# A change to a kernel

A Trainium2 kernel in raw Bass. Each change is traced through the code before it is run; then its result is given, and at the end why.

## The inputs

From the reference program:

~~~python
kernel_name = 'mk_macaron_d2_jaxref_r4_e5dcd2'
~~~

The reference program's inputs, by name, type and shape:

~~~text
L0_attn_x: float32 [4, 1024, 256]
L0_attn_Wq: float32 [256, 256]
L0_attn_Wk: float32 [256, 256]
L0_attn_Wv: float32 [256, 256]
L0_ffn_w_gate: float32 [16, 256]
L0_ffn_w1_e: float32 [16, 128, 256]
L0_ffn_w3_e: float32 [16, 128, 256]
L0_ffn_w2_e: float32 [16, 256, 128]
L0_ffn_w1_s: float32 [256, 256]
L0_ffn_w3_s: float32 [256, 256]
L0_ffn_w2_s: float32 [256, 256]
L1_attn_Wq: float32 [256, 256]
L1_attn_Wk: float32 [256, 256]
L1_attn_Wv: float32 [256, 256]
L1_attn_Wo: float32 [256, 256]
L1_attn_rel: float32 [16, 129]
L1_attn_ln_gamma: float32 [256]
L1_attn_ln_beta: float32 [256]
L1_ffn_weight: float32 [256, 256]
L1_ffn_bias: float32 [256]
~~~

## The kernel

This version passes the check below. Parts that the changes do not touch are left out, as marked.

~~~python
import numpy as np
import concourse.bass as bass
from concourse import mybir
from contextlib import ExitStack
F32 = mybir.dt.float32
F32R = mybir.dt.float32r
BF16 = mybir.dt.bfloat16
U32 = mybir.dt.uint32
ALU = mybir.AluOpType
ACT = mybir.ActivationFunctionType
AXIS = mybir.AxisListType
P = 128
BATCH, SEQ, D = 4, 1024, 256
KD = D // P
BT = SEQ // P
NT = BATCH * BT
CT = 4
CH = CT * P
NCH = NT // CT
E, F = 16, 128
# ... lines 21 to 24 left out
HG = 4
# ... lines 26 to 29 left out
BANK = 512
# ... lines 31 to 38 left out
class Sem:
    def __init__(self, handle):
        self.handle, self.value = handle, 0
    def on(self, instruction, by=1):
        self.value += by
        instruction.then_inc(self.handle, by)
        return self, self.value
    def dma(self, instruction):
        return self.on(instruction, 16)
class Waiter:
    def __init__(self, engine):
        self.engine, self.seen = engine, {}
    def wait(self, *marks):
        for sem, value in marks:
            if self.seen.get(sem, 0) < value:
                self.engine.wait_ge(sem.handle, value)
                self.seen[sem] = value
class Bank:
    def __init__(self, ap):
        self.ap, self.free = ap, []
def macaron(nc, x_d, wg_d, w1_d, w3_d, w2_d, aq_d, ak_d, av_d, fw_d, fb_d, lq_d, lk_d, lv_d, lo_d,
# ... lines 60 to 62 left out
    def sb(stack, name, shape, dt=F32):
        uid[0] += 1
        return stack.enter_context(nc.sbuf_tensor(f"{name}_{uid[0]}", shape, dt))
    sems = {}
    def S(name):
        if name not in sems:
            sems[name] = Sem(ctx.enter_context(nc.semaphore(name)))
        return sems[name]
    pe_i, act_i, dve_i, pool_i, sp_i = nc.tensor, nc.scalar, nc.vector, nc.gpsimd, nc.sync
    PE, ACTE, DVE, POOL, SP = (Waiter(e) for e in (pe_i, act_i, dve_i, pool_i, sp_i))
    with ctx:
        psum = ctx.enter_context(nc.psum_tensor("psum", [P, 8, BANK], F32))
# ... lines 75 to 80 left out
        X = sb(ctx, "x", [P, NT, D])
        ident = sb(ctx, "ident", [P, P])
# ... lines 83 to 86 left out
        POOL.wait(z)
        z = S("const").on(pool_i.affine_select(out=ident[:, :], in_=ident[:, :], compare_op=ALU.not_equal,
                                               fill=1.0, base=0, pattern=[[-1, P]], channel_multiplier=1))
        POOL.wait(z)
        ident_ok = S("const").on(pool_i.tensor_copy(identb[:, :], ident[:, :]))
        PE.wait(ident_ok)
        def split(stack, name, shape):
            return sb(stack, name + "_hi", shape, F32R), sb(stack, name + "_lo", shape, F32R)
        def split_weight(stage, hi, lo, loaded):
            ACTE.wait(loaded)
            m = S("w_hi").on(act_i.activation(hi, stage, ACT.Copy))
            POOL.wait(m, loaded)
            return S("w_lo").on(pool_i.tensor_tensor(lo, stage, hi.bitcast(F32), ALU.subtract))
        def three(out, a, b, first, last, ai, bi):
            (ah, al), (bh, bl) = a, b
            pe_i.matmul(out, ai(ah), bi(bh), start=first, stop=False)
            pe_i.matmul(out, ai(ah), bi(bl), start=False, stop=False)
            return pe_i.matmul(out, ai(al), bi(bh), start=False, stop=last)
        class Norm:
# ... lines 106 to 115 left out
            def moments(self, src, after=()):
# ... lines 117 to 125 left out
                ACTE.wait(m)
# ... lines 127 to 140 left out
            def go(self, src, dst, after=()):
                yield from self.moments(src, after)
                yield from self.rstd()
                for t in range(self.n):
                    m = S("ln").on(dve_i.tensor_scalar(dst[:, t, :], src[:, t, :], self.mv[:, t, 0:1],
                                                       self.r2[:, t:t + 1], ALU.subtract, ALU.mult))
                self.done = m
                yield
        def turn(src, dst, bank_of, ready, free):
            PE.wait(ready)
            for k in range(KD):
                bank = bank_of()
                PE.wait(*bank.free)
                for t in range(CT):
                    ins = pe_i.transpose(bank.ap[:, t * P:(t + 1) * P], src[:, t, k * P:(k + 1) * P], ident[:, :])
                m = S("turned").on(ins)
                ACTE.wait(m, *free)
                hi = S("xt_hi").on(act_i.activation(dst[0][:, k, :], bank.ap, ACT.Copy))
                DVE.wait(hi)
                m = S("xt_lo").on(dve_i.tensor_tensor(dst[1][:, k, :], bank.ap, dst[0][:, k, :].bitcast(F32),
                                                      ALU.subtract))
                bank.free = [hi, m]
                yield
            turn.done = m
            turn.read = S("turned"), S("turned").value
        def run(gen):
            for _ in gen:
                pass
        def moe(name, ready):
            with ExitStack() as st:
                banks = [Bank(psum[:, i, :]) for i in range(6)]
                outs = [Bank(psum[:, i, :]) for i in range(6, 8)]
# ... lines 173 to 180 left out
                xt = [split(st, f"xt{i}", [P, KD, CH]) for i in range(2)]
                ct = [sb(st, f"ct{i}", [3 * E, CH], BF16) for i in range(2)]
                xn = sb(st, "xn", [P, CT, D])
                norm = Norm(st, CT)
# ... lines 185 to 188 left out
                score = sb(st, "score", [P, CT, E])
# ... lines 190 to 203 left out
                parts = sb(st, "parts", [P, CT, 3 * E], BF16)
# ... lines 205 to 214 left out
                def load(src, dst, key):
# ... lines 216 to 220 left out
                    SP.wait(*stage_free[i])
# ... lines 222 to 230 left out
                ACTE.wait(z)
                POOL.wait(z)
# ... lines 233 to 239 left out
                POOL.wait(z)
                for part in range(3):
# ... lines 242 to 244 left out
                    POOL.wait(z)
                z = S("zero_dve").on(dve_i.memset(lower[:, :, :], 1.0))
                z2 = S("zero_dve").on(dve_i.memset(glower[:, :, :], 1.0))
                POOL.wait(z, z2)
# ... lines 249 to 272 left out
                def prepare(c):
# ... lines 274 to 286 left out
                    ACTE.wait(m)
# ... lines 288 to 344 left out
                    ACTE.wait(m, *ct_read[i])
# ... lines 346 to 349 left out
                ORDER = list(range(E, NX)) + list(range(E))
                sg_free, h_free, hs_free = [[], []], [[], []], [[], []]
                pending = {}
                def up(n):
# ... lines 354 to 372 left out
                    ACTE.wait(gm, *sg_free[j])
# ... lines 374 to 383 left out
                    ACTE.wait(m, *hs_free[j])
                    hi = S("h_hi").on(act_i.activation(hs[j][0][:, :], h[j][:, :], ACT.Copy))
                    POOL.wait(hi, *hs_free[j])
                    lo = S("h_lo").on(pool_i.tensor_tensor(hs[j][1][:, :], h[j][:, :],
# ... lines 388 to 390 left out
                def down(n):
                    c, e, j, hi, lo = pending.pop(n)
                    first, last = e == ORDER[0], e == ORDER[-1]
                    PE.wait(hi, w_ready["2", e // 2])
                    if first:
                        PE.wait(*outs[0].free, *outs[1].free)
# ... lines 397 to 404 left out
                    if last:
                        ACTE.wait(m, *ot_free)
# ... lines 407 to 411 left out
                def finish(c):
                    PE.wait(done_of[c])
                    for t2 in range(CT // 2):
# ... lines 415 to 422 left out
                        dst = X[:, c * CT + 2 * t2:c * CT + 2 * t2 + 2, :].rearrange("p t d -> p (t d)")
# ... lines 424 to 434 left out
                for n in range(NCH * NX):
# ... lines 436 to 445 left out
                    next(prep, None)
# ... lines 447 to 450 left out
                    if place < 3:
                        next(prep, None)
# ... lines 453 to 455 left out
                return [[finished[(b + 1) * BT // CT - 1]] for b in range(BATCH)]
        def attention_wide(ready):
            with ExitStack() as st:
                stage = sb(st, "stage", [P, KD, D])
                wq, wk, wv = (split(st, n, [P, KD, D]) for n in ("wq", "wk", "wv"))
                free = []
                for src, dst in ((aq_d, wq), (ak_d, wk), (av_d, wv)):
                    SP.wait(*free)
                    m = S("w_in0").dma(sp_i.dma_start(stage[:, :, :], src.rearrange("(k p) o -> p k o", p=P)))
                    m = split_weight(stage[:, :, :], dst[0][:, :, :], dst[1][:, :, :], m)
                    free = [m]
                PE.wait(m)
# ... lines 468 to 519 stand in the diff
                                for k in range(KD):
# ... lines 521 to 596 stand in the diff
                self.amax, self.scale, self.inv = (sb(stack, s, [P, self.nb]) for s in ("amax", "scale", "inv"))
                self.v, self.e, self.a, self.b, self.shift = (sb(stack, s, [P, self.nb, BLK]) for s in (
                    "scaled", "power", "even", "odd", "shift"))
                self.out = self.v
            def go(self, src, after, factor=None, free=()):
                blocks = src.rearrange("p (b k) -> p b k", k=BLK)
# ... lines 603 to 610 left out
                dv(dve_i.tensor_reduce(self.amax[:, :], blocks, AXIS.X, ALU.max, apply_absolute_value=True))
                yield
                if factor is not None:
                    factor = factor[:, :].unsqueeze(2).to_broadcast([P, self.n, D // BLK])
                    dv(dve_i.tensor_tensor(rows(self.amax), rows(self.amax), factor, ALU.mult))
                dv(dve_i.tensor_scalar(self.scale[:, :], self.amax[:, :], 1.0 / FP6_MAX, 1e-30, ALU.mult, ALU.max))
                m = dv(dve_i.reciprocal(self.inv[:, :], self.scale[:, :]))
# ... lines 618 to 630 left out
                ACTE.wait(power)
                m = S("shift").on(act_i.activation(shift, e, ACT.Copy, scale=ROUND_ODD))
                POOL.wait(m, scaled)
                m = S("odd").on(pool_i.tensor_tensor(b, shift, v, ALU.add))
                POOL.wait(m)
# ... lines 636 to 650 left out
        def take_turns(gens, width, apart, beside):
            waiting, active, rounds = list(gens), [], apart
            while waiting or active:
                if waiting and len(active) < width and rounds >= apart:
                    active.append(waiting.pop(0))
# ... lines 656 to 660 left out
        def fp6_linear(ready, beside=None):
            with ExitStack() as st:
                WIDTH = 3
# ... lines 664 to 676 left out
                flat = lambda a: a[:, :, :].rearrange("p t d -> p (t d)")
                w_in = S("w_in0").dma(sp_i.dma_start(wraw[:, :, :], fw_d.rearrange("(k p) i -> p k i", p=P)))
                mb = S("w_in1").dma(sp_i.dma_start(hbias[:, :], fb_d.unsqueeze(0).to_broadcast([P, D])))
                POOL.wait(mb)
                hb_ok = S("hb").on(pool_i.tensor_scalar(hbias[:, :], hbias[:, :], 0.5, None, ALU.mult))
                POOL.wait(hb_ok)
                wt_ok = []
                def weights():
                    yield from quant_w.go(flat(wraw), [w_in])
                    PE.wait(quant_w.done)
                    wd = quant_w.out[:, :, :].rearrange("p (o b) k -> p o (b k)", o=KD)
                    for k in range(KD):
# ... lines 689 to 693 left out
                        ACTE.wait(m)
                        hi = S("xt_hi").on(act_i.activation(wt[0][:, k, :], bank.ap[:, 0:D], ACT.Copy))
                        yield
                        DVE.wait(hi)
# ... lines 698 to 701 left out
                done = {}
                xm_free, out_free, xt_free = ([[] for _ in range(WIDTH)] for _ in range(3))
                def chunk(c):
                    i = c % WIDTH
                    norm, quant, xm, xt = norms[i], quants[i], xms[i], xts[i]
                    xc = X[:, c * CT:(c + 1) * CT, :]
                    yield from norm.moments(xc, ready[c * CT // BT])
                    ACTE.wait(norm.centre_ok, *xm_free[i])
                    for t in range(CT):
                        xm_ok = S("centred").on(act_i.activation(xm[:, t, :], xc[:, t, :], ACT.Identity,
                                                                 bias=norm.minus_mean[:, t:t + 1]))
                    POOL.wait(xm_ok, norm.centre_ok)
# ... lines 714 to 719 left out
                    PE.wait(quant.done)
                    turned = []
                    for k in range(KD):
# ... lines 723 to 728 left out
                        ACTE.wait(m, *xt_free[i])
                        hi = S("xt_hi").on(act_i.activation(xt[0][:, k, :], bank.ap, ACT.Copy))
# ... lines 731 to 733 left out
                    for k, (bank, hi) in enumerate(turned):
                        DVE.wait(hi, *xt_free[i])
                        lo = S("xt_lo").on(dve_i.tensor_tensor(xt[1][:, k, :], bank.ap, xt[0][:, k, :].bitcast(F32),
# ... lines 737 to 754 left out
                    for t2, (bank, m) in enumerate(product):
                        DVE.wait(m, biased)
                        dst = X[:, c * CT + 2 * t2:c * CT + 2 * t2 + 2, :].rearrange("p t d -> p (t d)")
# ... lines 758 to 766 left out
        class HeadTables:
# ... lines 768 to 775 left out
            def fill(self, stack, next_bank):
# ... lines 777 to 782 left out
                flat = lambda a: a[:, :, :].rearrange("p h n -> p (h n)")
                m = S("line0").on(pool_i.memset(line[:, :], MASKED))
                POOL.wait(m)
                z = S("line0").on(pool_i.memset(line[:, P + REL:RL], 0.0))
                SP.wait(z)
# ... lines 788 to 792 left out
                POOL.wait(m)
                m = S("line0").on(pool_i.tensor_copy(far[:, :], line[:, P - 1 + REL:P + REL]))
                POOL.wait(m)
                m = S("line0").on(pool_i.tensor_scalar(line[:, P - 1:P + REL], line[:, P - 1:P + REL], far[:, 0:1],
                                                       None, ALU.subtract))
                SP.wait(m)
                rel_out = S("rel_out").dma(sp_i.dma_start(self.rel_scr, line[:, :]))
                z = S("line0").on(pool_i.memset(flip[:, :], 0.0))
                POOL.wait(z)
# ... lines 802 to 806 left out
                for n, (src, dst) in enumerate(zip((lq_d, lk_d, lv_d), self.qkv)):
                    i = n % 2
                    SP.wait(*stage_free[i])
# ... lines 810 to 814 left out
                SP.wait(rel_out)
                PE.wait(flip_ok)
                full_free, left_free, ins_of = [], [], {}
                def fetch(h2):
                    i = (h2 // 2 + 1) % 2
                    SP.wait(*stage_free[i])
# ... lines 821 to 824 left out
                for h2 in range(0, HEADS, 2):
# ... lines 826 to 832 left out
                    ACTE.wait(m, *full_free)
# ... lines 834 to 842 left out
                    turned = S("flipped").on(ins)
                    now = full
                    for part in range(3):
                        ACTE.wait(m)
                        m = S("band").on(act_i.activation(self.band[:, part, h2:h2 + 2, :], now[:, :, :], ACT.Copy))
                        if part < 2:
                            POOL.wait(m)
# ... lines 850 to 853 left out
                        if part == 1:
                            ACTE.wait(turned)
# ... lines 856 to 861 left out
        def attention_heads(ready, tables):
            with ExitStack() as st:
                qk_scr = nc.dram_tensor("qk_scr", (2, 2, 3, D, SEQ), BF16, kind="Internal").ap()
# ... lines 865 to 868 left out
                NR = 3
# ... lines 870 to 872 left out
                NPT = 3 * HG
                pt = [sb(st, f"pt{i}", [P, BANK]) for i in range(NPT)]
                xn = sb(st, "xn", [P, CT, D])
                norm = Norm(st, CT)
                xt = split(st, "xt", [P, KD, CH])
                parts = [sb(st, f"part{i}", [P, KD, CH], BF16) for i in range(3)]
# ... lines 879 to 882 left out
                m3 = [sb(st, f"m3{i}", [P, HG * BT, 3]) for i in range(2)]
                mm = [sb(st, f"mm{i}", [P, HG * BT]) for i in range(2)]
                mt = sb(st, "mt", [HG * BT, P])
                mparts = sb(st, "mparts", [HG * BT, 3, P], BF16)
                ys = sb(st, "ys", [P, SEQ])
                rden = sb(st, "rden", [P, CT, HG])
                yt = sb(st, "yt", [P, BT, D])
                yd = sb(st, "yd", [P, KD, CH])
                y_banks = [Bank(psum[:, c, :]) for c in range(SEQ // BANK)]
                st_banks = [Bank(psum[:, 2 + i, :]) for i in range(3)]
                mx_banks = [Bank(psum[:, 5 + i, :]) for i in range(3)]
                at = {"st": 0, "mx": 0, "pt": 0}
# ... lines 895 to 897 left out
                def next_mx():
                    at["mx"] += 1
                    return mx_banks[(at["mx"] - 1) % 3]
                for y in y_banks:
                    y.free = [S("zero_dve").on(dve_i.memset(y.ap, 0.0))]
                for i in range(NR):
                    z = S("zero_dve").on(dve_i.memset(ks[i][KS_ROWS:KS_ROWS + MROWS, :, :], 1.0))
# ... lines 905 to 911 stand in the diff
                    par = b % 2
                    for c in range(SEQ // CH):
                        ch = slice(c * CH, (c + 1) * CH)
                        tile0 = b * BT + c * CT
                        xc = X[:, tile0:tile0 + CT, :]
                        for _ in norm.go(xc, xn, list(ready[b]) + xn_free):
                            yield
                        POOL.wait(norm.done)
                        added = S("y0").on(pool_i.tensor_tensor(xc, xc, xn[:, :, :], ALU.add))
                        x_added[b] = added
                        for _ in norm.go(xn, xn, [norm.done, added]):
                            yield
                        PE.wait(norm.done)
                        for k in range(KD):
                            bank = next_mx()
                            PE.wait(*bank.free)
                            for t in range(CT):
                                ins = pe_i.transpose(bank.ap[:, t * P:(t + 1) * P], xn[:, t, k * P:(k + 1) * P],
                                                     ident[:, :])
                            m = S("turned").on(ins)
                            xn_free[:] = [m]
                            ACTE.wait(m, *xt_free)
                            hi = S("xt_hi").on(act_i.activation(xt[0][:, k, :], bank.ap, ACT.Identity,
                                                                bias=gb[:, 1, k:k + 1], scale=gb[:, 0, k:k + 1]))
                            ACTE.wait(*rest_free)
                            full = S("xt_hi").on(act_i.activation(rest[:, :], bank.ap, ACT.Identity,
                                                                  bias=gb[:, 1, k:k + 1], scale=gb[:, 0, k:k + 1]))
                            bank.free = [full]
                            POOL.wait(full, *xt_free)
                            lo = S("xt_lo").on(pool_i.tensor_tensor(xt[1][:, k, :], rest[:, :],
                                                                    xt[0][:, k, :].bitcast(F32), ALU.subtract))
                            rest_free[:] = [lo]
                            yield
                        PE.wait(lo)
                        for n, (w, scale) in enumerate(((wq, DH ** -0.5), (wk, 1.0))):
                            for o in range(KD):
                                bank = next_mx()
                                PE.wait(*bank.free)
                                for k in range(KD):
# ... lines 951 to 957 stand in the diff
                                    out=rest[:, :], in0=bank.ap, scalar=scale, in1=parts[0][:, o, :],
                                    op0=ALU.mult, op1=ALU.subtract))
# ... lines 960 to 976 stand in the diff
                            for t in range(2):
                                tt = 2 * t2 + t
                                for k in range(KD):
                                    ins = three(bank.ap[:, t * D:(t + 1) * D], xt, wv, k == 0, k == KD - 1,
                                                lambda a: a[:, k, tt * P:(tt + 1) * P], lambda a: a[:, k, :])
                            m = S("proj").on(ins)
                            xt_free[:] = [m]
                            ACTE.wait(m, *v1_free[par])
                            t0 = c * CT + 2 * t2
                            m = S("v1").on(act_i.activation(
                                v1[par][:, t0:t0 + 2, :, 0:DH],
                                bank.ap.rearrange("p (t h d) -> p t h d", t=2, d=DH), ACT.Copy))
                            bank.free = [m]
                            v1_ok[b] = m
                            yield
                x_added = {}
                qs_free = [[] for _ in range(NR)]
                loaded = {}
                def load(u):
                    b, g = divmod(u, NHG)
                    par, r = b % 2, u % NR
                    SP.wait(scr_ok[b, 0], scr_ok[b, 1], *qs_free[r])
                    for s, pair in enumerate(SLOTS):
                        for n, (dst, part) in enumerate(zip((qs[r], ks[r]), pair)):
                            src = qk_scr[par, n, part, g * HG * DH:(g + 1) * HG * DH, :]
                            m = S(f"stack_in{r}").dma(sp_i.dma_start(
                                dst[s * DH:(s + 1) * DH, :, :], src.rearrange("(h d) s -> d h s", d=DH)))
                    loaded[u] = m
                    scr_free[par] = [m] + [x for x in scr_free[par] if x[0] is not m[0]]
                m_ok = {}
                m3_free = [[], []]
                mparts_free = []
                def maxima(u):
                    r, i2 = u % NR, u % 2
                    g = u % NHG
                    POOL.wait(*m3_free[i2])
# ... lines 1013 to 1015 left out
                    for h in range(HG):
                        for i in (x for pair in zip(range(BT - 1, -1, -1), range(BT // 2)) for x in pair):
                            col = h * BT + i
# ... lines 1019 to 1021 left out
                            cut = min(far, BANK) if w > BANK else 0
                            lhs = qs[r][0:KS_ROWS, h, i * P:(i + 1) * P]
                            if cut:
                                bank = next_mx()
                                PE.wait(*bank.free)
                                m = S("smax").on(pe_i.matmul(bank.ap[:, 0:cut], lhs, ks[r][0:KS_ROWS, h, 0:cut],
                                                             start=True, stop=True))
                                DVE.wait(m)
                                m = S("rmax").on(dve_i.tensor_reduce(m3[i2][:, col, 0:1], bank.ap[:, 0:cut],
                                                                     AXIS.X, ALU.max))
# ... lines 1032 to 1035 left out
                            m = S("smax").on(pe_i.matmul(bank.ap[:, 0:n], lhs, ks[r][0:KS_ROWS, h, cut:w],
                                                         start=True, stop=True))
                            DVE.wait(m)
                            if far > cut:
                                S("rmax").on(dve_i.tensor_reduce(m3[i2][:, col, 1:2], bank.ap[:, 0:far - cut],
                                                                 AXIS.X, ALU.max))
                            DVE.wait(*junk_free[col % NJ])
                            m = S("rmax").on(dve_i.tensor_tensor_reduce(
                                junk[col % NJ][:, 0:bw], bank.ap[:, far - cut:n], band_q[:, g * HG + h, 2 * P - bw:2 * P],
                                1.0, LOWEST, ALU.add, ALU.max, m3[i2][:, col, 2:3]))
                            junk_free[col % NJ] = [m]
                            bank.free = [m]
                            yield
# ... lines 1049 to 1054 stand in the diff
                    DVE.wait(m)
                    m = S("mm").on(dve_i.tensor_copy(mt[:, :], bank.ap[0:HG * BT, 0:P]))
                    bank.free = [m]
                    DVE.wait(m, *mparts_free)
                    for i in range(3):
# ... lines 1060 to 1062 left out
                        if i < 2:
                            m = S("mm").on(dve_i.tensor_tensor(mt[:, :], mt[:, :], mparts[:, i, :], ALU.subtract))
                            yield
                            DVE.wait(m)
                    SP.wait(m)
                    m = S("m_out").dma(sp_i.dma_start(m_scr[i2].rearrange("i c p -> c i p"), mparts[:, :, :]))
                    mparts_free[:] = [m]
                    SP.wait(m)
                    m_ok[u] = S(f"m_in{i2}").dma(sp_i.dma_start(
# ... lines 1072 to 1074 left out
                pt_free = [[] for _ in range(NPT)]
                ys_free, yt_free, yd_free, rden_free = [[], []], [], [], []
                finished = {}
                CELLS = [(0, 0), (0, 1), (1, 0), (4, 1), (1, 1), (2, 0), (5, 1), (2, 1), (3, 0), (6, 1), (3, 1),
                         (7, 1)]
                HALF = BANK // P
# ... lines 1081 to 1093 stand in the diff
                            PE.wait(*y_banks[c].free)
                        for h in range(HG):
                            ins = pe_i.matmul(y_banks[c].ap[h * MQ:h * MQ + DH + 1, q0 - c * BANK:BANK],
                                              v1[par][:, j, g * HG + h, :], pt[slots[h]][:, 0:(c + 1) * BANK - q0],
                                              start=(j == FIRST[c]), stop=(j == LAST[c]))
                        m = S("yv").on(ins)
                        for slot in slots:
                            pt_free[slot] = [m]
                        if j == LAST[c]:
                            ACTE.wait(m, *ys_free[c])
# ... lines 1104 to 1110 stand in the diff
                        b1 = min(q1, (j + 2) * P)
                        slots, marks = [], []
                        for h in range(HG):
                            bank = next_st()
                            PE.wait(*bank.free)
                            near = b1 > q0
                            ins = pe_i.matmul(bank.ap[:, 0:n], ks[r][:, h, j * P:(j + 1) * P], qs[r][:, h, q0:q1],
                                              start=True, stop=not near)
                            for i in range(3 if near else 0):
                                ins = pe_i.matmul(bank.ap[:, 0:b1 - q0], identb[:, :],
                                                  band[:, i, g * HG + h, q0 - j * P:b1 - j * P],
                                                  start=False, stop=(i == 2))
                            m = S("st").on(ins)
                            slot = at["pt"] % NPT
                            at["pt"] += 1
                            ACTE.wait(m, *pt_free[slot])
                            m = S("pexp").on(act_i.activation(pt[slot][:, 0:n], bank.ap[:, 0:n], ACT.Exp))
                            bank.free = [m]
# ... lines 1129 to 1144 stand in the diff
                        for t in range(CT):
                            tt = t4 * CT + t
                            ins = pe_i.transpose(bank.ap[:, t * P:(t + 1) * P], ys[:, tt * P:(tt + 1) * P],
                                                 ident[:, :])
                        m = S("yturn").on(ins)
                        ys_free[t4] = [m]
                        view = bank.ap.rearrange("p (t h n) -> p t h n", t=CT, h=HG)
                        DVE.wait(m, *rden_free)
                        m = S("rden").on(dve_i.reciprocal(rden[:, :, :], view[:, :, :, DH]))
                        DVE.wait(m, *yt_free)
                        m = S("ydiv").on(dve_i.tensor_tensor(
                            yt[:, t4 * CT:(t4 + 1) * CT, g * HG * DH:(g + 1) * HG * DH].rearrange(
                                "p t (h d) -> p t h d", d=DH),
                            view[:, :, :, 0:DH], rden[:, :, :].unsqueeze(3).to_broadcast([P, CT, HG, DH]), ALU.mult))
                        bank.free = [m]
                        rden_free[:] = [m]
# ... lines 1161 to 1166 stand in the diff
                            bank = next_mx()
                            PE.wait(m, *bank.free)
                            for t in range(CT):
                                ins = pe_i.transpose(bank.ap[:, t * P:(t + 1) * P],
                                                     yt[:, t4 * CT + t, k * P:(k + 1) * P], ident[:, :])
                            turned = S("yturn").on(ins)
                            ACTE.wait(turned, *yd_free)
                            copied = S("yd").on(act_i.activation(yd[:, k, :], bank.ap, ACT.Copy))
                            bank.free = [copied]
                            yield
                        for t2 in range(CT // 2):
                            bank = next_mx()
                            PE.wait(copied, *bank.free)
                            for t in range(2):
                                tt = 2 * t2 + t
                                for k in range(KD):
                                    ins = pe_i.matmul(bank.ap[:, t * D:(t + 1) * D], yd[:, k, tt * P:(tt + 1) * P],
# ... lines 1184 to 1187 left out
                            t0 = b * BT + t4 * CT + 2 * t2
                            dst = X[:, t0:t0 + 2, :].rearrange("p t d -> p (t d)")
                            added = S("heads_x").on(dve_i.tensor_tensor(dst, bank.ap, dst, ALU.add))
                            bank.free = [added]
                            yield
                    yt_free[:] = [turned]
                    m = added
                    finished[b] = m
                NU = BATCH * NHG
                run(project(0))
# ... lines 1198 to 1204 stand in the diff
                for u in range(NU):
                    b, g = divmod(u, NHG)
                    if g == 0:
                        proj = project(b + 1) if b + 1 < BATCH else iter(())
                    while m_ok.get(u) is None:
                        next(stream)
                        taken += 1
                    for step, _ in enumerate(attend(u)):
                        if taken < (u + 1.5 + step / ATTEND_STEPS) * MAXIMA_STEPS:
                            next(stream, None)
                            taken += 1
                        next(tail, None)
                        if step % 3 == 0:
                            next(proj, None)
                    if g == 1:
                        run(proj)
                    if u + NR < NU:
# ... lines 1222 to 1227 stand in the diff
        ready = [[m] for m in x_in]
        ready = moe("a", ready)
        ready = attention_wide(ready)
        ready = moe("b", ready)
        with ExitStack() as st:
            tables = HeadTables(st)
            ready = fp6_linear(ready, beside=tables.fill)
            ready = attention_heads(ready, tables)
        ready = fp6_linear(ready)
        for b in range(BATCH):
            SP.wait(*ready[b])
            m = S("x_out").dma(sp_i.dma_start(out_d[b].rearrange("(t p) d -> p t d", p=P),
                                              X[:, b * BT:(b + 1) * BT, :]))
        SP.wait(m)
def kernel(**inputs):
    import concourse.bacc as bacc
    from concourse.bass_utils import run_bass_kernel_spmd
    a = {k: np.asarray(v) for k, v in inputs.items()}
    def turned(w):
# ... lines 1247 to 1265 left out
    ins = [nc.dram_tensor(n + "_dram", v.shape, mybir.dt.from_np(v.dtype), kind="ExternalInput").ap()
# ... lines 1267 to 1271 left out
~~~

## The check

Each version is built for the chip and then run in the instruction-level simulator with its race detector on. The run must end, and the outputs must be finite and agree with the reference within bounds. A version can fail by a data race, a semaphore race, a deadlock, NaN or inf, wrong values, a read of memory that it has not written, or a refusal by the build. The simulator fills memory that was never written with NaN and refuses most reads of bytes that still belong to an earlier tile.

## Change 1, to the kernel above

~~~diff
--- before.py
+++ after.py
@@ -468,52 +468,54 @@
                 xn = sb(st, "xn", [P, CT, D])
                 norm = Norm(st, CT)
                 xt = split(st, "xt", [P, KD, CH])
-                qt = split(st, "qt", [P, KD, SEQ])
-                kt = split(st, "kt", [P, KD, SEQ])
-                v = split(st, "v", [P, BT, D])
+                qt, kt = ([split(st, f"{n}{i}", [P, KD, SEQ]) for i in range(2)] for n in ("qt", "kt"))
+                v = [split(st, f"v{i}", [P, BT, D]) for i in range(2)]
                 p = [sb(st, f"p{i}", [P, SEQ]) for i in range(2)]
                 pt = [split(st, f"pt{i}", [P, BT, P]) for i in range(2)]
                 mx = sb(st, "mx", [P, BT])
                 den = sb(st, "den", [P, BT])
                 rden = sb(st, "rden", [P, BT])
                 pairs = [Bank(psum[:, 2 * i:2 * i + 2, :].rearrange("p b n -> p (b n)")) for i in range(3)]
-                outs = [Bank(psum[:, 6 + i, 0:D]) for i in range(2)]
                 sc_pair, t_pair = pairs[0:2], pairs[2]
-                singles = [Bank(psum[:, i, :]) for i in range(8)]
+                outs = [Bank(psum[:, 6, i * D:(i + 1) * D]) for i in range(2)]
+                proj_bank = Bank(psum[:, 7, :])
+                singles = [Bank(psum[:, i, :]) for i in range(7)] + [proj_bank]
                 at = [0]
                 p_free, pt_free = [[], []], [[], []]
                 xt_free, xn_free = [], []
-                proj_free = []
+                proj_free, qkv_ok = [[], []], {}
                 def next_single():
                     at[0] += 1
                     return singles[(at[0] - 1) % 8]
-                for b in range(BATCH):
-                    for s_ in singles:
-                        s_.free = [m for q in pairs for m in q.free] + [m for o in outs for m in o.free]
+                def project(b, bank_of):
+                    par = b % 2
                     for c in range(SEQ // CH):
                         ch = slice(c * CH, (c + 1) * CH)
                         tile0 = b * BT + c * CT
-                        run(norm.go(X[:, tile0:tile0 + CT, :], xn, list(ready[b]) + xn_free))
-                        run(turn(xn, xt, next_single, norm.done, xt_free))
-                        xn_free = [turn.read]
-                        PE.wait(turn.done)
-                        for w, dst, scale in ((wq, qt, D ** -0.5), (wk, kt, 1.0)):
+                        yield from norm.go(X[:, tile0:tile0 + CT, :], xn, list(ready[b]) + xn_free)
+                        yield from turn(xn, xt, bank_of, norm.done, xt_free)
+                        xn_free[:] = [turn.read]
+                        turned = turn.done
+                        yield
+                        PE.wait(turned)
+                        for w, dst, scale in ((wq, qt[par], D ** -0.5), (wk, kt[par], 1.0)):
                             for o in range(KD):
-                                bank = next_single()
+                                bank = bank_of()
                                 PE.wait(*bank.free)
                                 for k in range(KD):
                                     ins = three(bank.ap, w, xt, k == 0, k == KD - 1,
                                                 lambda a: a[:, k, o * P:(o + 1) * P], lambda a: a[:, k, :])
                                 m = S("proj").on(ins)
-                                ACTE.wait(m, *proj_free)
+                                ACTE.wait(m, *proj_free[par])
                                 hi = S("p_hi").on(act_i.activation(dst[0][:, o, ch], bank.ap, ACT.Copy, scale=scale))
                                 DVE.wait(hi)
                                 m = S("p_lo").on(dve_i.scalar_tensor_tensor(
                                     out=dst[1][:, o, ch], in0=bank.ap, scalar=scale,
                                     in1=dst[0][:, o, ch].bitcast(F32), op0=ALU.mult, op1=ALU.subtract))
                                 bank.free = [m]
+                                yield
                         for t2 in range(CT // 2):
-                            bank = next_single()
+                            bank = bank_of()
                             PE.wait(*bank.free)
                             for t in range(2):
                                 tt = 2 * t2 + t
@@ -521,76 +523,93 @@
                                     ins = three(bank.ap[:, t * D:(t + 1) * D], xt, wv, k == 0, k == KD - 1,
                                                 lambda a: a[:, k, tt * P:(tt + 1) * P], lambda a: a[:, k, :])
                             m = S("proj").on(ins)
-                            ACTE.wait(m, *proj_free)
+                            xt_free[:] = [m]
+                            ACTE.wait(m, *proj_free[par])
                             dst = [a[:, c * CT + 2 * t2:c * CT + 2 * t2 + 2, :].rearrange("p t d -> p (t d)")
-                                   for a in v]
+                                   for a in v[par]]
                             hi = S("p_hi").on(act_i.activation(dst[0], bank.ap, ACT.Copy))
                             DVE.wait(hi)
                             m = S("p_lo").on(dve_i.tensor_tensor(dst[1], bank.ap, dst[0].bitcast(F32), ALU.subtract))
                             bank.free = [m]
-                        xt_free = [(S("proj"), S("proj").value)]
-                    qkv_ok = m
-                    for q in pairs + outs:
-                        q.free = [m for s_ in singles for m in s_.free]
-                    exp_ok, pt_ok = {}, {}
-                    def scores(i):
-                        pair = sc_pair[i % 2]
-                        PE.wait(qkv_ok, *pair.free)
-                        for c in range(SEQ // CH):
-                            for k in range(KD):
-                                ins = three(pair.ap[:, c * CH:(c + 1) * CH], qt, kt, k == 0, k == KD - 1,
-                                            lambda a: a[:, k, i * P:(i + 1) * P],
-                                            lambda a: a[:, k, c * CH:(c + 1) * CH])
-                        m = S("score").on(ins)
-                        DVE.wait(m)
-                        m = S("rowmax").on(dve_i.tensor_reduce(mx[:, i:i + 1], pair.ap, AXIS.X, ALU.max, negate=True))
-                        ACTE.wait(m, *p_free[i % 2])
-                        m = S("exp").on(act_i.activation(p[i % 2][:, :], pair.ap, ACT.Exp, bias=mx[:, i:i + 1],
-                                                         scale=1.0, accum_out=den[:, i:i + 1]))
-                        pair.free = [m]
-                        exp_ok[i] = m
-                    def turn_p(i):
-                        PE.wait(exp_ok[i], *t_pair.free)
-                        for k in range(BT):
-                            ins = pe_i.transpose(t_pair.ap[:, k * P:(k + 1) * P], p[i % 2][:, k * P:(k + 1) * P],
-                                                 ident[:, :])
-                        m = S("pt").on(ins)
-                        p_free[i % 2] = [m]
-                        flat = [a[:, :, :].rearrange("p t d -> p (t d)") for a in pt[i % 2]]
-                        ACTE.wait(m, *pt_free[i % 2])
-                        hi = S("pt_hi").on(act_i.activation(flat[0], t_pair.ap, ACT.Copy))
-                        DVE.wait(hi)
-                        m = S("pt_lo").on(dve_i.tensor_tensor(flat[1], t_pair.ap, flat[0].bitcast(F32), ALU.subtract))
-                        t_pair.free = [m]
-                        pt_ok[i] = m
-                        DVE.wait(exp_ok[i])
-                        m = S("rden").on(dve_i.reciprocal(rden[:, i:i + 1], den[:, i:i + 1]))
-                        DVE.wait(m)
-                    def values(i):
-                        out = outs[i % 2]
-                        PE.wait(pt_ok[i], *out.free)
-                        for k in range(BT):
-                            ins = three(out.ap, pt[i % 2], v, k == 0, k == BT - 1,
-                                        lambda a: a[:, k, :], lambda a: a[:, k, :])
-                        m = S("pv").on(ins)
-                        pt_free[i % 2] = [m]
-                        DVE.wait(m)
-                        dst = X[:, b * BT + i, :]
-                        m = S("att_x").on(dve_i.scalar_tensor_tensor(
-                            out=dst, in0=out.ap, scalar=rden[:, i:i + 1], in1=dst, op0=ALU.mult, op1=ALU.add))
-                        out.free = [m]
-                        return m
-                    scores(0)
-                    for i in range(BT):
-                        if i + 1 < BT:
-                            scores(i + 1)
-                        turn_p(i)
-                        if i:
-                            values(i - 1)
-                    last = values(BT - 1)
-                    proj_free = [(S("pv"), S("pv").value)]
+                            yield
+                    qkv_ok[b] = m
+                exp_ok, pt_ok, last = {}, {}, {}
+                def scores(n):
+                    b, i = divmod(n, BT)
+                    pair = sc_pair[n % 2]
+                    PE.wait(qkv_ok[b], *pair.free)
+                    for c in range(SEQ // CH):
+                        for k in range(KD):
+                            ins = three(pair.ap[:, c * CH:(c + 1) * CH], qt[b % 2], kt[b % 2], k == 0, k == KD - 1,
+                                        lambda a: a[:, k, i * P:(i + 1) * P],
+                                        lambda a: a[:, k, c * CH:(c + 1) * CH])
+                    m = S("score").on(ins)
+                    DVE.wait(m)
+                    m = S("rowmax").on(dve_i.tensor_reduce(mx[:, i:i + 1], pair.ap, AXIS.X, ALU.max, negate=True))
+                    ACTE.wait(m, *p_free[n % 2])
+                    m = S("exp").on(act_i.activation(p[n % 2][:, :], pair.ap, ACT.Exp, bias=mx[:, i:i + 1],
+                                                     scale=1.0, accum_out=den[:, i:i + 1]))
+                    pair.free = [m]
+                    exp_ok[n] = m
+                def turn_p(n):
+                    i = n % BT
+                    PE.wait(exp_ok[n], *t_pair.free)
+                    for k in range(BT):
+                        ins = pe_i.transpose(t_pair.ap[:, k * P:(k + 1) * P], p[n % 2][:, k * P:(k + 1) * P],
+                                             ident[:, :])
+                    m = S("pt").on(ins)
+                    p_free[n % 2] = [m]
+                    flat = [a[:, :, :].rearrange("p t d -> p (t d)") for a in pt[n % 2]]
+                    ACTE.wait(m, *pt_free[n % 2])
+                    hi = S("pt_hi").on(act_i.activation(flat[0], t_pair.ap, ACT.Copy))
+                    DVE.wait(hi)
+                    m = S("pt_lo").on(dve_i.tensor_tensor(flat[1], t_pair.ap, flat[0].bitcast(F32), ALU.subtract))
+                    t_pair.free = [m]
+                    pt_ok[n] = m
+                    DVE.wait(exp_ok[n])
+                    m = S("rden").on(dve_i.reciprocal(rden[:, i:i + 1], den[:, i:i + 1]))
+                    DVE.wait(m)
+                def values(n):
+                    b, i = divmod(n, BT)
+                    out = outs[n % 2]
+                    PE.wait(pt_ok[n], *out.free)
+                    for k in range(BT):
+                        ins = three(out.ap, pt[n % 2], v[b % 2], k == 0, k == BT - 1,
+                                    lambda a: a[:, k, :], lambda a: a[:, k, :])
+                    m = S("pv").on(ins)
+                    pt_free[n % 2] = [m]
+                    DVE.wait(m)
+                    dst = X[:, n, :]
+                    m = S("att_x").on(dve_i.scalar_tensor_tensor(
+                        out=dst, in0=out.ap, scalar=rden[:, i:i + 1], in1=dst, op0=ALU.mult, op1=ALU.add))
+                    out.free = [m]
+                    last[b] = m
+                run(project(0, next_single))
+                in_use = [m for s_ in singles for m in s_.free]
+                for q in pairs + outs:
+                    q.free = in_use
+                scores(0)
+                proj = iter(())
+                for n in range(NT):
+                    b, i = divmod(n, BT)
+                    if i == BT - 1:
+                        run(proj)
+                    if n + 1 < NT:
+                        scores(n + 1)
+                    next(proj, None)
+                    next(proj, None)
+                    turn_p(n)
+                    next(proj, None)
+                    if n:
+                        values(n - 1)
+                    if i == 0:
+                        if b:
+                            proj_free[(b + 1) % 2] = [(S("pv"), S("pv").value)]
+                        proj = project(b + 1, lambda: proj_bank) if b + 1 < BATCH else iter(())
+                    next(proj, None)
+                values(NT - 1)
                 fence()
-                return [[last]] * BATCH
+                return [[last[b]] for b in range(BATCH)]
         class Quantize:
             def __init__(self, stack, n):
                 self.n, self.nb = n, n * D // BLK
@@ -905,7 +924,7 @@
                 for i in range(2):
                     z = S("zero_dve").on(dve_i.memset(v1[i][:, :, :, DH:DH + 1], 1.0))
                 PE.wait(z)
-                xt_free, xn_free, parts_free, rest_free = [], [], [], []
+                xt_free, xn_free, parts_free, rest_free = [], [], [[] for _ in range(KD)], []
                 scr_free = {0: [], 1: []}
                 v1_free, v1_ok, scr_ok = [[], []], {}, {}
                 def project(b):
@@ -951,7 +970,7 @@
                                     ins = three(bank.ap, w, xt, k == 0, k == KD - 1,
                                                 lambda a: a[:, k, o * P:(o + 1) * P], lambda a: a[:, k, :])
                                 m = S("proj").on(ins)
-                                ACTE.wait(m, *parts_free)
+                                ACTE.wait(m, *parts_free[o])
                                 m = S("part").on(act_i.activation(parts[0][:, o, :], bank.ap, ACT.Copy, scale=scale))
                                 DVE.wait(m, *rest_free)
                                 m = S("rest").on(dve_i.scalar_tensor_tensor(
@@ -960,17 +979,17 @@
                                 bank.free = [m]
                                 ACTE.wait(m)
                                 m = S("part").on(act_i.activation(parts[1][:, o, :], rest[:, :], ACT.Copy))
-                                POOL.wait(m, *parts_free)
+                                POOL.wait(m, *parts_free[o])
                                 m = S("part2").on(pool_i.tensor_tensor(parts[2][:, o, :], rest[:, :],
                                                                        parts[1][:, o, :], ALU.subtract))
                                 rest_free[:] = [m]
+                                SP.wait(m, *scr_free[par])
+                                for i in range(3):
+                                    out = S(f"scr_out{n}").dma(sp_i.dma_start(
+                                        qk_scr[par, n, i, o * P:(o + 1) * P, ch], parts[i][:, o, :]))
+                                parts_free[o] = [out]
+                                scr_ok[b, n] = out
                                 yield
-                            SP.wait(m, *scr_free[par])
-                            for i in range(3):
-                                out = S(f"scr_out{n}").dma(sp_i.dma_start(
-                                    qk_scr[par, n, i].rearrange("(o p) s -> p o s", p=P)[:, :, ch], parts[i][:, :, :]))
-                            parts_free[:] = [out]
-                            scr_ok[b, n] = out
                         for t2 in range(CT // 2):
                             bank = next_mx()
                             PE.wait(*bank.free)
@@ -1049,6 +1068,7 @@
                     DVE.wait(m)
                     m = S("mm").on(dve_i.tensor_reduce(mm[i2][:, :], m3[i2][:, :, :], AXIS.X, ALU.max, negate=True))
                     m3_free[i2] = [m]
+                    yield
                     bank = next_mx()
                     PE.wait(m, *bank.free)
                     m = S("smax").on(pe_i.transpose(bank.ap[0:HG * BT, 0:P], mm[i2][:, :], ident[:, :]))
@@ -1081,13 +1101,15 @@
                 assert sorted(CELLS) == [(j, c) for j in range(BT) for c in range(SEQ // BANK) if j < (c + 1) * HALF]
                 FIRST, LAST = [{c: next(j for j, h in cells if h == c) for c in range(SEQ // BANK)}
                                for cells in (CELLS, CELLS[::-1])]
+                due = []
+                def run_due():
+                    job, *args = due.pop(0)
+                    job(*args)
                 def attend(u):
                     b, g = divmod(u, NHG)
                     r, par = u % NR, b % 2
                     PE.wait(m_ok[u], v1_ok[b])
-                    due = []
-                    def values(cell, slots, marks):
-                        j, c = cell
+                    def values(j, c, slots, marks):
                         q0 = max(j * P, c * BANK)
                         PE.wait(*marks)
                         if j == FIRST[c]:
@@ -1104,7 +1126,7 @@
                             ys_ok[u, c] = S("ys").on(act_i.activation(ys[:, c * BANK:(c + 1) * BANK],
                                                                       y_banks[c].ap, ACT.Copy))
                             y_banks[c].free = [ys_ok[u, c]]
-                        return m
+                        v1_free[par] = [m]
                     for j, c in CELLS:
                         q0, q1 = max(j * P, c * BANK), (c + 1) * BANK
                         n = q1 - q0
@@ -1129,16 +1151,16 @@
                             slots.append(slot)
                             marks.append(m)
                             yield
-                        due.append(((j, c), slots, marks))
+                        due.append((values, j, c, slots, marks))
                         if len(due) > 2:
-                            values(*due.pop(0))
+                            run_due()
                     qs_free[r] = [(S("st"), S("st").value)]
-                    for d in due:
-                        m = values(*d)
-                    v1_free[par] = [m]
                 ys_ok = {}
                 def conclude(u):
                     b, g = divmod(u, NHG)
+                    while not all((u, c) in ys_ok for c in range(SEQ // BANK)):
+                        yield
+                    yield
                     for t4 in range(BT // CT):
                         bank = next_mx()
                         PE.wait(ys_ok[u, t4], *bank.free)
@@ -1161,6 +1183,7 @@
                         yield
                     if g < NHG - 1:
                         return
+                    yield
                     DVE.wait(x_added[b])
                     for t4 in range(BT // CT):
                         for k in range(KD):
@@ -1198,7 +1221,7 @@
                 for u in range(min(NR, NHG)):
                     load(u)
                 ATTEND_STEPS = HG * len(CELLS)
-                MAXIMA_STEPS = HG * BT + 6
+                MAXIMA_STEPS = HG * BT + 7
                 stream = (x for u in range(NU) for x in maxima(u))
                 taken = 0
                 proj, tail = iter(()), iter(())
@@ -1222,6 +1245,8 @@
                         load(u + NR)
                     run(tail)
                     tail = conclude(u)
+                while due:
+                    run_due()
                 run(tail)
                 fence()
                 return [[finished[b]] for b in range(BATCH)]
~~~

### Trace

**Step 1. Hunks in order.**
- `attention_wide` allocation: `qt`, `kt` and `v` doubled by batch parity. `outs` become two halves of PSUM bank 6, bank 7 becomes `proj_bank`, and `singles` stay eight banks.
- `project(b, bank_of)` becomes a generator; `xt_free` and `xn_free` are changed in place, and `proj_free` is per parity.
- `scores`, `turn_p` and `values` are numbered by n = 0..31. `mx`, `den` and `rden` are still indexed by i. The driver interleaves `proj`, and `last` is kept per batch.
- `attention_heads`: `parts_free` becomes a list per `o`. The scratch DMAs move inside the `o` loop, three per `(n, o)`, still on `scr_out{n}`.
- `maxima`: one extra yield, with `MAXIMA_STEPS` + 1.
- `attend`: `due` is shared over units, `values` is queued as a job, and `v1_free` is set inside it.
- `conclude`: yields until `ys_ok` exists. The end drains `due`.

**Step 2. Space in attention_wide.** Per partition:
- stage 2048
- weights 3·2·2048 = 12288
- xn 4096
- xt 8192
- q and k: 2·2·16384 = 65536
- v 2·16384 = 32768
- p 8192
- pt 16384
- three small tiles 96

The sum is 149600. With X at 32768 and the identities at 768 it is 183136, against about 212992 usable. Norm and some globals are left out, but 29 KB remain, so this is no likely refusal.

**Step 3. Are `qt[par]`, `kt[par]` and `v[par]` overwritten while read?** project(1) writes parity 1 with an empty list, which is first use. At n = 8, `values(7)` is issued first, then `proj_free[0] = [(S("pv"), ...)]`, then project(2) is made. PE matmuls finish in program order, so this mark also covers scores 0..7. ACT waits for it before `hi`, and DVE follows through `DVE.wait(hi)`. At n = 16 the same holds for parity 1 with `values(15)`. Readers: at n = 7 `run(proj)` comes before `scores(8)`, which waits on `qkv_ok[1]`. Both directions are covered.

**Step 4. Is `xt` or `xn` reused too soon across yields?** `turn` receives the list `xt_free` itself and expands it at `ACTE.wait(m, *free)`. It holds the last `proj` mark of the previous chunk, later than every read of `xt`. `xn_free[:] = [turn.read]` is read when the next `norm.go` is called. Only one project generator is alive at a time. The body of `moments` is left out.

**Step 5. Columns shared over batches.** `rowmax(n+8)` rewrites `mx[:, i]` after `DVE.wait(exp_ok[n])` in `turn_p(n)`. `exp(n+8)` rewrites `den[:, i]` after waiting on a rowmax that DVE issued behind the wait for the reciprocal of n. Those close.

**Step 6. Bank 6 with two halves.** `values(n)` writes one half after `PE.wait(pt_ok[n], *out.free)`, and `out.free` is `att_x(n-2)`. Does anything put `att_x(n-1)`, a DVE read of the other half, before it?
- Iteration n issues rowmax(n+1), pt_lo(n), rden(n), then att_x(n-1).
- By `values(n)` PE has waited for exp(n+1), pt_lo(n) and att_x(n-2), all tied to DVE work earlier than att_x(n-1).
- For n ≥ 24 `proj` is empty and adds no wait.

So the bank is not ordered, though the bytes differ. The Trainium skill (PSUM page) says that a TensorE write and a VectorE read in one bank and quadrant collide only when they coincide. Between pv(n-1) and `values(n)` stand twelve score matmuls and eight transposes, up to n = 29. Those transposes start after pt_lo(n), and only a short reciprocal and a 256-column att_x follow it on DVE. Overlap is possible in principle and unlikely in time. The `start` of one half clears bits only after the other group has ended, so the sums stay intact.

**Step 7. Hand-over of banks.** After project(0), `in_use` gathers the marks of all singles for pairs and outs, and `proj_bank` keeps its own. Later projections use only bank 7. No overlap.

**Step 8. Scratch DMAs in project of the heads.** Walk b = 0, c = 0 with `scr_out0` at zero.
- n = 0, o = 0: three DMAs of `parts[i][:, 0, :]`, each +16; `parts_free[0] = [(scr_out0, 48)]`.
- n = 0, o = 1: `ACTE.wait(m, *parts_free[1])` sees an empty list. Three more DMAs follow `SP.wait(m, *scr_free[par])`, where `m` is Pool's `part2` and `scr_free[0]` is empty. The semaphore heads for 96; `parts_free[1] = [(scr_out0, 96)]`.
- n = 1, o = 0: `ACTE.wait(m, *parts_free[0])` waits for `scr_out0 >= 48`, then overwrites `parts[0][:, 0, :]`.

Does any line hold the second three DMAs until the first three have landed? SP waits only on `part2`. The engines feeding `part2` for o = 1 wait on `rest_free`, bank marks and an empty `parts_free[1]`, none of them a DMA completion. So six DMAs may be in flight on one semaphore, with a wait at its middle value.

Ring order does not rescue it. The skill's DMA page says that completion is not FIFO per issuing engine. It also says that two DMAs in flight sharing a semaphore let a wait for the first be met by the second's early increments. The value 48 can be composed of increments from o = 1 while an o = 0 store is still reading `parts`. ACT has not seen `scr_out0` before, so `Waiter.seen` does not suppress the wait.

**Step 9. How the removed block behaved.** Earlier all three stores of one n carried both halves, and the next n waited on their total before writing `parts`. The following group on `scr_out0` came only after that, so one group was in flight and every wait named the full count. That protection left with the block. At c = 1, n = 0, the wait for `parts_free[0]` is on `scr_out1` at 48, while the o = 1 stores of n = 1 may be in flight: the same pattern again. `scr_ok[b, n]` names the latest total, which is sound for `load`.

**Step 10. Shared `due`.** Each job carries its own `values` closure, so `g`, `par` and `u` are right. At most three cells, 12 slots of `NPT` = 12, are pending before `run_due`. The last two jobs of u run at cells 3 and 4 of u+1, and `v1_free` is read lazily long after. `conclude` yields until both `ys_ok` exist, and its transposes are issued before cell (3, 0) of the next unit rewrites `ys`. The final drain comes before `run(tail)`. No fault.

**Step 11. Extra yield in maxima.** It adds only a program point, and the later `PE.wait(m, *bank.free)` stands. Every wait names a mark already issued, so no cycle arises.

**Step 12. Weighing.** Two places remain. The bank 6 sharing depends on timing that probably keeps the accesses apart, though it could surface as B. The middle-value wait on `scr_out{n}` is structural: it appears in the first chunk of the first heads projection and needs only two unordered groups of increments. The forecast is a semaphore race there, with a data race on `parts` as its consequence.

Verdict before the run: it fails with a semaphore race (chance of passing: 12 in 100).

### Result

The version failed with a data race.

~~~text
PsumBankConflict: PSUM bank conflict (core 0): PE WRITE(psum) and the earlier DVE READ(psum) both use PSUM bank 6, partitions 0-31, and nothing orders them: the earlier instruction is DVE instruction #851 and engine PE is only synchronized with DVE instructions through #850.
Prior Instruction I-8039 : DVE TensorScalarPtr wait:S[pv]>=6 out=[dt.float32@x_1_set+1280:[[8192, 128], [1, 256]]] in=[dt.float32@psum_set+3328:[[4096, 128], [1, 256]], dt.float32@rden_97_set+5:[[8, 128], [1, 1]], dt.float32@x_1_set+1280:[[8192, 128], [1, 256]]] op0=AluOpType.mult reverse0=False op1=AluOpType.add reverse1=False apply_transpose=False is_tensor_scalar_addr=False is_scalar_tensor_tensor=True is_tensor_tensor_scan=False negate_second_output=False  update:S[att_x]++1
Current Instruction I-8076 :  PE Matmult wait:S[att_x]>=5 out=[dt.float32@psum_set+3072:[[4096, 128], [1, 256]]] in=[dt.float32r@v0_hi_85_set:[[2048, 128], [1, 256]], dt.float32r@pt0_hi_91_set:[[1024, 128], [1, 128]]] start_tensor_calc=True stop_tensor_calc=False tile_size=(128, 128) tile_position=(0, 0) 
~~~

## Trying a fix

Step 6 found it: `values(6)`'s matmul (`att_x` >= 5, offset 3072) follows `att_x(5)` (`pv` >= 6, offset 3328), DVE #851, while PE knows #850. It must wait for both halves' `free`. Step 8's shared `scr_out{n}` is cured by numbering semaphores and `scr_ok` by `o`.

~~~diff
--- before.py
+++ after.py
@@ -573,5 +573,5 @@
                     b, i = divmod(n, BT)
                     out = outs[n % 2]
-                    PE.wait(pt_ok[n], *out.free)
+                    PE.wait(pt_ok[n], *outs[0].free, *outs[1].free)
                     for k in range(BT):
                         ins = three(out.ap, pt[n % 2], v[b % 2], k == 0, k == BT - 1,
@@ -986,8 +986,8 @@
                                 SP.wait(m, *scr_free[par])
                                 for i in range(3):
-                                    out = S(f"scr_out{n}").dma(sp_i.dma_start(
+                                    out = S(f"scr_out{o}").dma(sp_i.dma_start(
                                         qk_scr[par, n, i, o * P:(o + 1) * P, ch], parts[i][:, o, :]))
                                 parts_free[o] = [out]
-                                scr_ok[b, n] = out
+                                scr_ok[b, o] = out
                                 yield
                         for t2 in range(CT // 2):
~~~

PE now waits for `att_x(n-1)`, whose `pv(n-1)` is already issued, so no cycle arises. Each `scr_out{o}` group follows ACT's wait for the previous group's full count, through `part2`; `load` still waits for keys 0 and 1, which now cover both halves. No space or semaphore is added. The remaining risk is a fault hidden behind the first, likely in generator interleavings over left-out lines. Chance of passing: 77 in 100.

The patched version passed the check.

The run confirms that the build passes with all three edits in place. The scratch edits were never tested apart from the bank edit, so the run does not prove them, and the patched version was not run on a chip. The added wait cures the fault: `values(n)` now follows `att_x(n-1)`. It gives up the overlap of the matmuls of `values(n)` with that read, and keeps the rest of the change.

## Why change 1 failed

The deciding rule is in the message and on the PSUM page of the Trainium skill: two engines in one bank and quadrant must be ordered, disjoint columns included. Before the change, separate banks, `psum[:, 6 + i, 0:D]`, protected these lines. By that page a chip is harmed if the accesses coincide (`PSUM_COLLISION`, wrong reads); whether they would coincide was not tried on a chip.

The trace in hindsight. Step 6 found the exact gap, "So the bank is not ordered", then discounted it: "Overlap is possible in principle and unlikely in time." It assumed that timing excuses a missing order, though the check's race detector asks for an ordering wait, and no printed line supplies one.

Step 12 then ranked the scratch stores first. `attention_wide(ready)` is called before `attention_heads(ready, tables)`, so bank 6 is met first.

Step 6 also singled out n ≥ 24 as the span without projection waits. Such waits add order only while a generator still yields work, and the failure came already at `values(6)`, which is called at n = 7, when the generator of `project(1)` has already finished.

The second fault, of Steps 8 and 9, a wait for 48 on `scr_out0` with six stores possibly in flight, stands in the failing code and agrees with the skill's DMA page. No run reported it. The patched version counts the stores of each `o` on a semaphore of their own, and each later group on it follows ACT's wait for the full count of the group before.

Step 10 is wrong that leftover jobs run "at cells 3 and 4 of u+1". Two are already queued, so they run at that unit's first and second cells; its conclusion is unaffected.

To carry over. When a change packs two rotating PSUM buffers into one bank, check that each TensorE write is ordered with every access that another engine makes to that bank in the same quadrants, the other half's reader included, and do not let estimated timing or incidental waits from interleaved work stand in for that order.
